# Attention phase: splitting the constant loads over several semaphores and moving the waits on them to first use

A Trainium2 kernel in raw Bass, reviewed for correctness before it was run.

## The reference

~~~python
import numpy as np
import jax
import jax.numpy as jnp
def _softmax(x, axis=-1):
    return jax.nn.softmax(x, axis=axis)
def _gelu(x):
    return jax.nn.gelu(x, approximate=True)
def _silu(x):
    return jax.nn.silu(x)
def _sigmoid(x):
    return jax.nn.sigmoid(x)
def _layernorm(x, axis=-1, eps=1e-05):
    m = jnp.mean(x, axis=axis, keepdims=True)
    v = jnp.var(x, axis=axis, keepdims=True)
    return (x - m) / jnp.sqrt(v + eps)
def _scatter_add(tgt, idx, src, axis=0):
    return tgt.at[idx].add(src)
def _segment_sum(src, seg, n):
    return jax.ops.segment_sum(src, seg, n)
kernel_name = 'mk_decoder_preln_d1_seqx_r4_1f12a7'
def setup_inputs(seed: int=0):
    np.random.seed(seed)
    _w = jnp.asarray
    def _rec_inputs():
        import jax
        import jax.numpy as jnp
        _rk = jax.random.key(seed)
        x = 7.22e-05 + 1 * jax.random.normal(jax.random.fold_in(_rk, 1), (4, 1024, 256), jnp.float32)
        _lenS = 1024 - jax.random.randint(jax.random.fold_in(_rk, 7), (4,), 0, max(1, 1024 // 4) + 1, jnp.int32)
        _lenS2 = 77 - jax.random.randint(jax.random.fold_in(_rk, 8), (4,), 0, max(1, 77 // 4) + 1, jnp.int32)
        _ctx_1024P = jax.random.normal(jax.random.fold_in(_rk, 11), (4, 16, 256), jnp.float32)
        _ctx_1024c = jax.random.dirichlet(jax.random.fold_in(_rk, 511), 0.3 * jnp.ones((16,), jnp.float32), (4, 77))
        _ctx_1024t = jnp.einsum('bsk,bkd->bsd', _ctx_1024c, _ctx_1024P)
        _ctx_1024t = _ctx_1024t * jax.lax.rsqrt(jnp.mean(jnp.square(_ctx_1024t)) + 1e-12) * 0.953939
        ctx_1024 = 4.13588e-05 + 0.999923 * (_ctx_1024t + 0.3 * jax.random.normal(jax.random.fold_in(_rk, 611), (4, 77, 256), jnp.float32))
        itok_BxS_1_4095 = jax.random.randint(jax.random.fold_in(_rk, 12), (4, 1024), 1, 1024, jnp.int32)
        return (x, ctx_1024, itok_BxS_1_4095)
    x, ctx_1024, itok_BxS_1_4095 = _rec_inputs()
    def _L0_attn_setup():
        import jax, jax.numpy as jnp
        import numpy as np
        B, L, DM, ED, N, R, K = (2, 256, 256, 512, 16, 64, 4)
        key = jax.random.key(seed)
        ks = jax.random.split(key, 8)
        s = 0.02
        x = jax.random.normal(ks[0], (B, L, DM), jnp.float32)
        in_proj_w = jax.random.normal(ks[1], (2 * ED, DM), jnp.float32) * s
        conv_w = jax.random.normal(ks[2], (ED, 1, K), jnp.float32) * 0.3
        x_proj_w = jax.random.normal(ks[3], (R + 2 * N, ED), jnp.float32) * s
        dt_proj_w = jax.random.normal(ks[4], (ED, R), jnp.float32) * R ** (-0.5)
        dt_proj_b = jax.random.uniform(ks[5], (ED,), jnp.float32, minval=-4.6, maxval=-2.3)
        A_log = jnp.log(jnp.tile(jnp.arange(1, N + 1, dtype=jnp.float32), (ED, 1)))
        D = jnp.ones((ED,), jnp.float32)
        out_proj_w = jax.random.normal(ks[6], (DM, ED), jnp.float32) * s
        return dict(x=x, in_proj_w=in_proj_w, conv_w=conv_w, x_proj_w=x_proj_w, dt_proj_w=dt_proj_w, dt_proj_b=dt_proj_b, A_log=A_log, D=D, out_proj_w=out_proj_w)
    _L0_attn_all = _L0_attn_setup()
    _L0_attn_in = {k: v for k, v in _L0_attn_all.items() if k in ('in_proj_w', 'conv_w', 'x_proj_w', 'dt_proj_w', 'dt_proj_b', 'A_log', 'D', 'out_proj_w')}
    del _L0_attn_all
    def _L0_xattn_setup():
        import jax, jax.numpy as jnp
        import numpy as np
        EMBED_DIM = 256
        NUM_HEADS = 16
        HEAD_DIM = EMBED_DIM // NUM_HEADS
        ROPE_BASE = 10000.0
        def _apply_rope(q, position_ids):
            hd = q.shape[-1]
            inv_freq = 1.0 / ROPE_BASE ** (jnp.arange(0, hd, 2, dtype=jnp.float32) / hd)
            ang = position_ids.astype(jnp.float32)[:, :, None] * inv_freq
            cos = jnp.cos(ang)[:, :, None, :]
            sin = jnp.sin(ang)[:, :, None, :]
            q1, q2 = (q[..., :hd // 2], q[..., hd // 2:])
            return jnp.concatenate([q1 * cos - q2 * sin, q2 * cos + q1 * sin], axis=-1)
        key = jax.random.key(seed)
        ks = jax.random.split(key, 12)
        B, T, M, D = (4, 512, 512, EMBED_DIM)
        query = jax.random.normal(ks[0], (B, T, D), dtype=jnp.float32)
        k_in = jax.random.normal(ks[1], (B, M, D), dtype=jnp.float32)
        v_in = jax.random.normal(ks[2], (B, M, D), dtype=jnp.float32)
        query_position_ids = jnp.sort(jax.random.randint(ks[3], (B, T), 0, 1024), axis=-1).astype(jnp.int64)
        lim = float(np.sqrt(6.0 / (D + D)))
        Wq = jax.random.uniform(ks[4], (D, D), minval=-lim, maxval=lim, dtype=jnp.float32)
        Wk = jax.random.uniform(ks[5], (D, D), minval=-lim, maxval=lim, dtype=jnp.float32)
        Wv = jax.random.uniform(ks[6], (D, D), minval=-lim, maxval=lim, dtype=jnp.float32)
        Wo = jax.random.uniform(ks[7], (D, D), minval=-lim, maxval=lim, dtype=jnp.float32)
        bq = jnp.zeros((D,), jnp.float32)
        bk = jnp.zeros((D,), jnp.float32)
        bv = jnp.zeros((D,), jnp.float32)
        bo = jnp.zeros((D,), jnp.float32)
        return dict(query=query, key=k_in, value=v_in, query_position_ids=query_position_ids, Wq=Wq, bq=bq, Wk=Wk, bk=bk, Wv=Wv, bv=bv, Wo=Wo, bo=bo)
    _L0_xattn_all = _L0_xattn_setup()
    _L0_xattn_in = {k: v for k, v in _L0_xattn_all.items() if k in ('Wq', 'bq', 'Wk', 'bk', 'Wv', 'bv', 'Wo', 'bo')}
    del _L0_xattn_all
    def _L0_ffn_setup():
        import jax, jax.numpy as jnp
        import numpy as np
        H = 256
        F = 1024
        E = 8
        TOP_K = 2
        B, S = (1, 512)
        key = jax.random.key(seed)
        k0, k1, k2, k3 = jax.random.split(key, 4)
        hidden_states = jax.random.normal(k0, (B, S, H), dtype=jnp.float32)
        gate_w = jax.random.normal(k1, (E, H), dtype=jnp.float32) * 0.02
        gate_up_w = jax.random.normal(k2, (E, 2 * F, H), dtype=jnp.float32) * 0.02
        down_w = jax.random.normal(k3, (E, H, F), dtype=jnp.float32) * 0.02
        return {'hidden_states': hidden_states, 'gate_w': gate_w, 'gate_up_w': gate_up_w, 'down_w': down_w}
    _L0_ffn_all = _L0_ffn_setup()
    _L0_ffn_in = {k: v for k, v in _L0_ffn_all.items() if k in ('gate_w', 'gate_up_w', 'down_w')}
    del _L0_ffn_all
    return {'x': x, 'ctx_1024': ctx_1024, 'itok_BxS_1_4095': itok_BxS_1_4095, 'L0_attn_in_proj_w': _L0_attn_in['in_proj_w'], 'L0_attn_conv_w': _L0_attn_in['conv_w'], 'L0_attn_x_proj_w': _L0_attn_in['x_proj_w'], 'L0_attn_dt_proj_w': _L0_attn_in['dt_proj_w'], 'L0_attn_dt_proj_b': _L0_attn_in['dt_proj_b'], 'L0_attn_A_log': _L0_attn_in['A_log'], 'L0_attn_D': _L0_attn_in['D'], 'L0_attn_out_proj_w': _L0_attn_in['out_proj_w'], 'L0_xattn_Wq': _L0_xattn_in['Wq'], 'L0_xattn_bq': _L0_xattn_in['bq'], 'L0_xattn_Wk': _L0_xattn_in['Wk'], 'L0_xattn_bk': _L0_xattn_in['bk'], 'L0_xattn_Wv': _L0_xattn_in['Wv'], 'L0_xattn_bv': _L0_xattn_in['bv'], 'L0_xattn_Wo': _L0_xattn_in['Wo'], 'L0_xattn_bo': _L0_xattn_in['bo'], 'L0_ffn_gate_w': _L0_ffn_in['gate_w'], 'L0_ffn_gate_up_w': _L0_ffn_in['gate_up_w'], 'L0_ffn_down_w': _L0_ffn_in['down_w']}
def reference(x, ctx_1024, itok_BxS_1_4095, L0_attn_in_proj_w, L0_attn_conv_w, L0_attn_x_proj_w, L0_attn_dt_proj_w, L0_attn_dt_proj_b, L0_attn_A_log, L0_attn_D, L0_attn_out_proj_w, L0_xattn_Wq, L0_xattn_bq, L0_xattn_Wk, L0_xattn_bk, L0_xattn_Wv, L0_xattn_bv, L0_xattn_Wo, L0_xattn_bo, L0_ffn_gate_w, L0_ffn_gate_up_w, L0_ffn_down_w):
    import jax
    import jax.numpy as jnp
    def _L0_attn_ref(x, in_proj_w, conv_w, x_proj_w, dt_proj_w, dt_proj_b, A_log, D, out_proj_w):
        import jax, jax.numpy as jnp
        import numpy as np
        B, L, DM, ED, N, R, K = (2, 256, 256, 512, 16, 64, 4)
        xz = jnp.einsum('bld,ed->ble', x, in_proj_w)
        xp, z = (xz[..., :ED], xz[..., ED:])
        xc = jax.lax.conv_general_dilated(xp.transpose(0, 2, 1), conv_w, window_strides=(1,), padding=[(K - 1, 0)], feature_group_count=ED, dimension_numbers=('NCH', 'OIH', 'NCH'))
        xc = jax.nn.silu(xc.transpose(0, 2, 1))
        dBC = jnp.einsum('ble,fe->blf', xc, x_proj_w)
        dt, Bm, Cm = (dBC[..., :R], dBC[..., R:R + N], dBC[..., R + N:])
        delta = jax.nn.softplus(jnp.einsum('blr,er->ble', dt, dt_proj_w) + dt_proj_b)
        A = -jnp.exp(A_log)
        dA = jnp.exp(delta[..., None] * A)
        BX = delta[..., None] * Bm[:, :, None, :] * xc[..., None]
        def comb(c1, c2):
            a1, b1 = c1
            a2, b2 = c2
            return (a1 * a2, b1 * a2 + b2)
        _, hs = jax.lax.associative_scan(comb, (dA, BX), axis=1)
        y = jnp.einsum('blen,bln->ble', hs, Cm) + D * xc
        out = jnp.einsum('ble,de->bld', y * jax.nn.silu(z), out_proj_w)
        return out
    def _L0_xattn_ref(query, key, value, query_position_ids, Wq, bq, Wk, bk, Wv, bv, Wo, bo):
        import jax, jax.numpy as jnp
        import numpy as np
        EMBED_DIM = 256
        NUM_HEADS = 16
        HEAD_DIM = EMBED_DIM // NUM_HEADS
        ROPE_BASE = 10000.0
        def _apply_rope(q, position_ids):
            hd = q.shape[-1]
            inv_freq = 1.0 / ROPE_BASE ** (jnp.arange(0, hd, 2, dtype=jnp.float32) / hd)
            ang = position_ids.astype(jnp.float32)[:, :, None] * inv_freq
            cos = jnp.cos(ang)[:, :, None, :]
            sin = jnp.sin(ang)[:, :, None, :]
            q1, q2 = (q[..., :hd // 2], q[..., hd // 2:])
            return jnp.concatenate([q1 * cos - q2 * sin, q2 * cos + q1 * sin], axis=-1)
        B, T, D = query.shape
        M = key.shape[1]
        H, hd = (NUM_HEADS, HEAD_DIM)
        scaling = 1.0 / np.sqrt(hd)
        q = (query @ Wq.T + bq).reshape(B, T, H, hd)
        k = (key @ Wk.T + bk).reshape(B, M, H, hd)
        v = (value @ Wv.T + bv).reshape(B, M, H, hd)
        q = _apply_rope(q, query_position_ids)
        scores = jnp.einsum('bthd,bmhd->bhtm', q, k) * scaling
        attn = jax.nn.softmax(scores, axis=-1)
        out = jnp.einsum('bhtm,bmhd->bthd', attn, v).reshape(B, T, D)
        return out @ Wo.T + bo
    def _L0_ffn_ref(hidden_states, gate_w, gate_up_w, down_w):
        import jax, jax.numpy as jnp
        import numpy as np
        H = 256
        F = 1024
        E = 8
        TOP_K = 2
        B, S = (1, 512)
        b, s, h = hidden_states.shape
        x = hidden_states.reshape(-1, h)
        router_logits = x @ gate_w.T
        probs = jax.nn.softmax(router_logits.astype(jnp.float32), axis=-1)
        topw, sel = jax.lax.top_k(probs, TOP_K)
        topw = topw / jnp.sum(topw, axis=-1, keepdims=True)
        topw = topw.astype(x.dtype)
        combine = jnp.sum(jax.nn.one_hot(sel, E, dtype=x.dtype) * topw[..., None], axis=1)
        gu = jnp.einsum('th,efh->etf', x, gate_up_w)
        gate, up = (gu[..., :F], gu[..., F:])
        hact = up * jax.nn.gelu(gate, approximate=False)
        expert_out = jnp.einsum('etf,ehf->eth', hact, down_w)
        out = jnp.einsum('eth,te->th', expert_out, combine)
        return out.reshape(b, s, h)
    x = x + _L0_attn_ref(_layernorm(x, axis=-1), L0_attn_in_proj_w, L0_attn_conv_w, L0_attn_x_proj_w, L0_attn_dt_proj_w, L0_attn_dt_proj_b, L0_attn_A_log, L0_attn_D, L0_attn_out_proj_w)
    x = x + _L0_xattn_ref(_layernorm(x, axis=-1), ctx_1024, ctx_1024, itok_BxS_1_4095, L0_xattn_Wq, L0_xattn_bq, L0_xattn_Wk, L0_xattn_bk, L0_xattn_Wv, L0_xattn_bv, L0_xattn_Wo, L0_xattn_bo)
    x = x + _L0_ffn_ref(_layernorm(x, axis=-1), L0_ffn_gate_w, L0_ffn_gate_up_w, L0_ffn_down_w)
    return x
_drawn_inputs = setup_inputs
def setup_inputs(seed=0):
    import zlib
    import numpy as np
    out = dict(_drawn_inputs(seed))
    spreads = {'L0_attn_D': (1.0, 0.2),
     'L0_xattn_bq': (0.0, 0.1),
     'L0_xattn_bk': (0.0, 0.1),
     'L0_xattn_bv': (0.0, 0.1),
     'L0_xattn_bo': (0.0, 0.1)}
    factors = {}
    for name, (base, spread) in spreads.items():
        noise = np.random.default_rng([zlib.crc32(name.encode()), seed]).standard_normal(out[name].shape)
        drawn = base * np.exp(spread * noise) if base else spread * noise
        out[name] = jnp.asarray(drawn.astype(out[name].dtype))
    for name, factor in factors.items():
        out[name] = (out[name] * factor).astype(out[name].dtype)
    return out
~~~

## The kernel before

This version passed the check below.

Parts that the change does not touch are left out, as marked.

~~~python
import numpy as np
import concourse.bass as bass
from concourse import mybir
from contextlib import ExitStack
F32, BF16, I32, U32 = mybir.dt.float32, mybir.dt.bfloat16, mybir.dt.int32, mybir.dt.uint32
ACT = mybir.ActivationFunctionType
ALU = mybir.AluOpType
AXX = mybir.AxisListType.X
P = 128
BANK = 512
EPS = 1e-5
EXP_LIMIT = 30.0
EXP_LN = "natural_log_exp_and_others"
SILU = "silu_and_others"
PAIRS, SINGLES = 31, 9
STEPS = PAIRS + SINGLES
W1_RING = 6
def mamba_phase(nc, x, in_w, conv_w, xproj_w, dtproj_w, dtproj_b, a_log, d_vec, out_w, ident_c, c_rows_dram, x1):
    NB, T, DM = x.shape
    ED, KC = conv_w.shape
    N = a_log.shape[1]
    R = dtproj_w.shape[0]
    KD = DM // P
    KE = ED // P
    CT = BANK
    TI = CT // P
    HALVES = T // CT
    NCH = NB * HALVES
    STEPS = N * KE
    TOTAL = NCH * STEPS
    ONE_ROW, C0, B0 = R, R + 32, R + 32 + N
    A_RING, BXT, HC = 6, 3, 4
    AHEAD, LAG = 3, 5
    TAIL = KC - 1
    G = 4
    NG = N // G
    xv = x.rearrange("b (c i p) d -> (b c) p i d", p=P, i=TI)
    x1v = x1.rearrange("b (c i p) d -> (b c) p i d", p=P, i=TI)
    with ExitStack() as ctx:
        def sb(name, shape, dt=F32):
            return ctx.enter_context(nc.sbuf_tensor(name, shape, dt))
        def sem(name):
            return ctx.enter_context(nc.semaphore(name))
# ... lines 44 to 77 left out
        ps = ctx.enter_context(nc.psum_tensor("m_ps", [P, 8, BANK], F32))
        Y, BX, J = 0, 4, 6
# ... lines 80 to 96 left out
        N_CONST = 16 * 9
        LN = 2 * TI + 2
# ... lines 99 to 120 left out
        LN_AT, AGGR_AT, EPS_AT, RSTD_AT, APPLY_AT = (51, 52, 53, 54), 56, 57, 59, 60
        XT_AT = (1, 2)
        GATE_AT = (5, 6)
        IN_AT, CONV_AT = (5, 9, 13, 17), (9, 13, 17, 21)
        D_AT = (7, 11, 15, 19)
        YT_AT = (21, 22, 23, 24)
        SILU_AT = 25
        Z_AT = (25, 27, 59, 61)
        XP_AT, BT_AT = 30, 35
        DT_AT = (36, 37, 41, 42)
        U_AT = (41, 42, 46, 48)
        UT_AT = (46, 47, 49, 51)
        OUT_AT = (51, 55)
        block = ctx.enter_context(nc.Block())
        @block.sync
        def _(sp):
            sp.dma_start(x_in[:], xv[0]).then_inc(x_loaded, 16)
            sp.dma_start(ident[:], ident_c).then_inc(w_in_loaded, 16)
            sp.dma_start(w_in[:], in_w.rearrange("(c p) e -> p c e", p=P)).then_inc(w_in_loaded, 16)
            xw = xproj_w.rearrange("(c p) f -> p c f", p=P)
            for dst, src in [(wconv[:], conv_w.rearrange("(c p) k -> p c k", p=P)),
# ... lines 142 to 146 left out
                             (w_out[:], out_w.rearrange("(c p) d -> p c d", p=P))]:
                sp.dma_start(dst, src).then_inc(consts, 16)
            def c_rows(h):
                return c_rows_dram[(h + 1) // HALVES, :, ((h + 1) % HALVES) * CT:((h + 1) % HALVES + 1) * CT]
            def load_c(h, g):
# ... lines 152 to 154 left out
                sp.dma_start(c_bc[:, g * G:(g + 1) * G, :],
                             src.unsqueeze(0).to_broadcast([P, G, CT])).then_inc(cb_loaded[g], 16)
            for h in range(-1, NCH + 1):
                has_p, has_e = h + 1 < NCH, h - 1 >= 0
# ... lines 159 to 179 left out
        def _(pool):
# ... lines 181 to 201 left out
            def pair(k):
# ... lines 203 to 211 left out
                p.tensor_tensor(hc_ring[:, k % HC, :, :], h_ring[:, n % 2, e:e + 2, :],
                                c_bc[:, n, :].unsqueeze(1).to_broadcast([P, 2, CT]), ALU.mult).then_inc(hc_done, 1)
            def slot(h, s, at, has_p, has_s, has_e):
                c = h + 1
# ... lines 216 to 220 left out
                if has_p:
                    if c == 0 and s == 0:
                        pool.wait_ge(consts, N_CONST)
                        for e in range(KE):
                            p.tensor_tensor(diag[:, e, :], ident[:], dvec[:, e:e + 1].to_broadcast([P, P]),
# ... lines 226 to 241 left out
        def _(act):
# ... lines 243 to 271 left out
            def slot(h, s, at, has_p, has_s, has_e):
# ... lines 273 to 282 left out
                if has_p:
# ... lines 284 to 287 left out
                    if c == 0 and s == XT_AT[1] + 1:
                        act.wait_ge(consts, N_CONST)
                        a.activation(negA[:], negA[:], ACT.Exp).then_inc(negA_ready, 1)
                        act.wait_ge(negA_ready, 1)
# ... lines 292 to 318 left out
                if has_p:
# ... lines 320 to 337 left out
                    for e in range(KE):
                        if s == UT_AT[e] + 1:
                            if e == 0 and c >= 2:
                                act.wait_ge(bxT_ready, STEPS * (c - 1))
                            emptying("UT", c, e, ut_done, KE * c + e + 1, uT[:, c % 2, :, e * P:(e + 1) * P],
                                     src=bank("UT", c, e).rearrange("p (i f) -> p i f", f=P))
            a.preload_act_table_set(EXP_LN)
            slots(slot)
        @block.vector
        def _(dve):
# ... lines 348 to 363 left out
            def conv(c, e, k):
                done = TAIL * (KE * c + e)
                src, tap = bank("IN", c, e), TAIL - k
                if k == 0:
                    dve.wait_ge(in_done, KE * c + e + 1)
                    if c:
                        dve.wait_ge(d_done, KE * (c - 1) + e + 1)
                    v.tensor_scalar(xc[:, e, :], src, wconv[:, e, tap:tap + 1], None, ALU.mult).then_inc(conv_step, 1)
                    if c % HALVES == 0:
                        v.tensor_copy(tail[:, e, :], src[:, CT - TAIL:CT])
                    return
                dve.wait_ge(conv_step, done + k)
                ins = v.scalar_tensor_tensor(out=xc[:, e, k:CT], in0=src[:, 0:CT - k], scalar=wconv[:, e, tap:tap + 1],
                                             in1=xc[:, e, k:CT], op0=ALU.mult, op1=ALU.add)
                if k < TAIL:
# ... lines 379 to 381 left out
            def slot(h, s, at, has_p, has_s, has_e):
# ... lines 383 to 405 left out
                if has_p:
                    if c == 0 and s == 0:
                        dve.wait_ge(consts, N_CONST)
                    for e in range(KE):
                        if CONV_AT[e] <= s < CONV_AT[e] + KC:
# ... lines 411 to 438 left out
        def _(pe):
            t = nc.tensor
            def begin(kind, c, i=0):
                if nth[kind, c, i]:
                    pe.wait_ge(emptied[bank_of[kind][i]], nth[kind, c, i])
                return bank(kind, c, i)
            def turned(out, src, done):
                for i in range(TI):
                    last = t.transpose(out[:, i * P:(i + 1) * P], src(i), ident[:])
                last.then_inc(done, 1)
            def bx(k):
# ... lines 450 to 455 left out
            def y(k):
                c, n, e = k // STEPS, k % STEPS // KE, k % KE
                pe.wait_ge(hc_done, k // 2 + 1)
                for i in range(TI):
                    if n == 0 and e == 0 and c > 0:
                        pe.wait_ge(gated, TI * (c - 1) + i + 1)
                    last = t.matmul(ps[:, Y + i, e * P:(e + 1) * P], hc_ring[:, k // 2 % HC, e % 2, i * P:(i + 1) * P],
                                    ident[:], is_transpose=True, start=(n == 0 and e == 0), stop=(n == N - 1),
                                    skip_group_check=True)
                last.then_inc(y_done, 1)
# ... lines 466 to 472 left out
            def slot(h, s, at, has_p, has_s, has_e):
# ... lines 474 to 490 left out
                if has_p:
                    if c == 0 and s == XP_AT:
                        pe.wait_ge(consts, N_CONST)
                        pe.wait_ge(blank, 1)
                    for i in range(KD):
# ... lines 496 to 557 left out
def attention_phase(nc, x1, ctx_t, pos, wq, wk, wv, wo, bq, bk, bv, bo, ident_c, head_mask_c, v_mask_c, inv_freq_c, gate_w,
                    x2, xn2, logits):
    NBR, T, DM = x1.shape
    M = ctx_t.shape[1] // NBR
    NH, HD, E = 16, 16, gate_w.shape[1]
    HP = NH // 2
    KD = DM // P
    CH = BANK
    TI = CH // P
    NC = NBR * T // CH
    CB = T // CH
    HM = HP // 2 * M
    SCALE = HD ** -0.5
    UNITS = v_mask_c.shape[1]
    ROWS = [min(P, HP * M - g * P) for g in range(UNITS)]
    REP = 3
    assert (UNITS - 1) * P % M + P <= REP * M and M - 1 + P <= REP * M
    TWO_PI = 2 * np.pi
# ... lines 576 to 578 left out
    ROUND = 1.5 * 2 ** 23
    PI_IN = 3.1415925
    HT = 2 * TI
    TOTAL = HT * NC
    HALVES = 2 * NC
    FIRST, LAST = -2 * HT, TOTAL + 2 * HT
    P_RING, T_RING = 3, 3
    START = -HT
# ... lines 587 to 589 left out
    with ExitStack() as ctx:
        def sb(name, shape, dt=F32):
            return ctx.enter_context(nc.sbuf_tensor(name, shape, dt))
        def sem(name):
            return ctx.enter_context(nc.semaphore(name))
        ident = sb("t_ident", [P, P])
        wq_sb, wk_sb, wv_sb, wo_sb = (sb(f"t_{n}", [P, KD, DM]) for n in ("wq", "wk", "wv", "wo"))
        gw_sb = sb("t_gw", [P, KD, E])
        bq_bc, bv_bc, bo_bc = (sb(f"t_{n}", [P, DM]) for n in ("bq", "bv", "bo"))
        bk_col = sb("t_bk", [P, KD])
        mask = sb("t_mask", [P, HP])
# ... lines 601 to 628 left out
        ps = ctx.enter_context(nc.psum_tensor("t_ps", [P, 8, BANK], F32))
        S_BANK, T_BANK, O_BANK, J_BANK = 0, 4, 6, 7
        angle_consts, k_consts, consts = sem("t_angle_consts"), sem("t_k_consts"), sem("t_consts")
        k_done, k_evac, k_blocks = sem("t_k_done"), sem("t_k_evac"), sem("t_k_blocks")
        v_done, v_evac, v_masked = sem("t_v_done"), sem("t_v_evac"), sem("t_v_masked")
        trig_step, sin_done = sem("t_trig_step"), sem("t_sin_done")
        x_loaded = sem("t_x_loaded")
        ln1, log1, rstd1_ready, xn_ready = sem("t_ln1"), sem("t_log1"), sem("t_rstd1_ready"), sem("t_xn_ready")
        ln2, log2, rstd2_ready, xn2_ready = sem("t_ln2"), sem("t_log2"), sem("t_rstd2_ready"), sem("t_xn2_ready")
        xt_done, q_done, qt_done = sem("t_xt_done"), sem("t_q_done"), sem("t_qt_done")
        out_done, nt_done, lg_done = sem("t_out_done"), sem("t_nt_done"), sem("t_lg_done")
        emptied = sem("t_emptied")
        rope_step, bo_added = sem("t_rope_step"), sem("t_bo_added")
        s_done, max_done, exp_done = sem("t_s_done"), sem("t_max_done"), sem("t_exp_done")
        sum_done, recip_done, norm_done = sem("t_sum_done"), sem("t_recip_done"), sem("t_norm_done")
        tr_done, tr_evac, pv_done, o_evac = sem("t_tr_done"), sem("t_tr_evac"), sem("t_pv_done"), sem("t_o_evac")
        x2_stored, xn2_kept = sem("t_x2_stored"), sem("t_xn2_kept")
        V_FILLS = NBR * UNITS // 2
        N_ANGLE, N_K, N_CONST = 16 * 2, 16 * (3 + REP * KD), 16 * 9
        LN, ROPE = 2 * TI + 1, 6
        jobs_at = [[("XT", 0, 1), ("XT", 1, 1)], [("Q", 0, 1)], [("Q", 1, 1), ("NT", 0, -2)], [("NT", 1, -2)],
                   [("LG", 0, -2)], [("OUT", 0, -1)], [("OUT", 1, -1), ("QT", 0, 1)], [("QT", 1, 1)]]
        def jobs(g):
            return [(kind, g // HT + ahead, i) for kind, i, ahead in jobs_at[g % HT] if 0 <= g // HT + ahead < NC]
        nth = {job: n for n, job in enumerate(job for g in range(FIRST, LAST) for job in jobs(g))}
        def wait_emptied(eng, kind, c, i=0):
            eng.wait_ge(emptied, nth[kind, c, i] + 1)
        def units(g):
            half, at = g // TI, g % TI
            found = [(half - 2, 4)] if at == 0 else [(half - 1, 0), (half - 1, 1)] if at == 1 else [(half - 1, at)]
            return [(h, u) for h, u in found if 0 <= h < HALVES]
        VALUES_AT = [START + n * (HT - 1) // V_FILLS for n in range(V_FILLS)]
        def step_of(g):
            return g // HT, g // TI % 2, g % TI
        def probs_of(g):
            return probs[:, g // TI % P_RING, g % TI, :].rearrange("p (h m) -> p h m", m=M)
        def scores_of(g):
            two = ps[:, S_BANK + 2 * (g % 2):S_BANK + 2 * (g % 2) + 2, 0:HM]
            return two.rearrange("p a (h m) -> p a h m", m=M)
        job_bank = ps[:, J_BANK, :]
        block = ctx.enter_context(nc.Block())
        @block.sync
        def _(sp):
            sp.dma_start(xa[:, 0, :, :], x1c[0]).then_inc(x_loaded, 16)
            for loaded, pairs in (
                    (k_consts, [(ctx_rep[:, c, :, r * M:(r + 1) * M],
                                 ctx_t[c * P:(c + 1) * P, :].rearrange("p (b m) -> p b m", m=M))
                                for c in range(KD) for r in range(REP)] +
                     [(wk_sb[:], wk.rearrange("(c p) e -> p c e", p=P)), (bk_col[:], bk), (mask[:], head_mask_c)]),
                    (angle_consts, [(pos_i[:], pos), (inv_freq[:], inv_freq_c)])):
                for dst, src in pairs:
                    sp.dma_start(dst, src).then_inc(loaded, 16)
            for dst, src in [(ident[:], ident_c), (wv_sb[:], wv.rearrange("(c p) e -> p c e", p=P)),
                             (bv_bc[:], bv.unsqueeze(0).to_broadcast([P, DM])), (v_mask[:], v_mask_c),
                             (wq_sb[:], wq.rearrange("(c p) e -> p c e", p=P)),
                             (bq_bc[:], bq.unsqueeze(0).to_broadcast([P, DM])),
                             (wo_sb[:], wo.rearrange("(c p) e -> p c e", p=P)),
                             (gw_sb[:], gate_w.rearrange("(c p) e -> p c e", p=P)),
                             (bo_bc[:], bo.unsqueeze(0).to_broadcast([P, DM]))]:
                sp.dma_start(dst, src).then_inc(consts, 16)
            for c in range(1, NC):
                sp.wait_ge(x_loaded, 16 * c)
                sp.dma_start(xa[:, c, :, :], x1c[c]).then_inc(x_loaded, 16)
            for c in range(NC):
                wait_emptied(sp, "OUT", c, 1)
                sp.dma_start(x2c[c], xa[:, c, :, :]).then_inc(x2_stored, 16)
                sp.wait_ge(xn2_ready, TI * c + TI)
                if c:
# ... lines 697 to 701 left out
        def _(pool):
            tt = nc.gpsimd.tensor_tensor
            def mask_values(b):
                for u in range(UNITS):
                    pool.wait_ge(v_evac, (b * UNITS + u) // 2 + 1)
                    v = v_all[:, b, u, :].rearrange("p (a h d) -> p a h d", a=2, d=HD)
                    tt(v, v, v_mask[:, u, :].unsqueeze(1).unsqueeze(3).to_broadcast([P, 2, HP, HD]),
                       ALU.mult).then_inc(v_masked, 1)
            def normalise(g):
                pool.wait_ge(recip_done, g + 1)
                tt(probs_of(g), probs_of(g), rtotal[:, g % 2, :].unsqueeze(2).to_broadcast([P, HP, M]),
                   ALU.mult).then_inc(norm_done, 1)
            def half(t, n):
                return t[:].rearrange("p i (h d) -> p i h d", d=HD)[:, :, :, n * HD // 2:(n + 1) * HD // 2]
            def rope(c, k):
                def table(t):
                    return t[:, c * TI:(c + 1) * TI, :].unsqueeze(2).to_broadcast([P, TI, NH, HD // 2])
                if k == 0:
                    pool.wait_ge(sin_done, 2)
                    wait_emptied(pool, "Q", c, 1)
                    wait_emptied(pool, "Q", c, 0)
                if k:
                    pool.wait_ge(rope_step, ROPE * c + k)
                if k == 2 and c:
                    pool.wait_ge(qt_done, KD * c)
                ins = (lambda: tt(rope_a[:], half(q_in, 0), table(cos_t), ALU.mult),
                       lambda: tt(rope_b[:], half(q_in, 1), table(sin_t), ALU.mult),
                       lambda: tt(half(q_rot, 0), rope_a[:], rope_b[:], ALU.subtract),
                       lambda: tt(rope_a[:], half(q_in, 1), table(cos_t), ALU.mult),
                       lambda: tt(rope_b[:], half(q_in, 0), table(sin_t), ALU.mult),
                       lambda: tt(half(q_rot, 1), rope_a[:], rope_b[:], ALU.add))[k]()
                ins.then_inc(rope_step, 1)
            pool.wait_ge(consts, 16 * 9)
            for g in range(FIRST, LAST):
                c, q = g // HT, g % HT
                if g == -2:
                    mask_values(0)
                if 0 <= g - 1 < TOTAL:
                    normalise(g - 1)
                if 0 <= c + 1 < NC and q in (3, 4, 5):
                    for k in (2 * (q - 3), 2 * (q - 3) + 1):
                        rope(c + 1, k)
                if 0 <= c < NC and q == 1:
                    pool.wait_ge(xn_ready, TI * c + TI)
                    tt(xa[:, c, :, :], xa[:, c, :, :], bo_bc[:].unsqueeze(1).to_broadcast([P, TI, DM]),
                       ALU.add).then_inc(bo_added, 1)
                if q == 0 and c >= 0 and c % CB == 0 and c // CB + 1 < NBR:
                    mask_values(c // CB + 1)
        @block.scalar
        def _(act):
# ... lines 752 to 757 left out
            def exps(g):
                act.wait_ge(max_done, g + 1)
                half = g // TI
                if half >= P_RING and g % TI == 0:
                    act.wait_ge(tr_done, UNITS * (half - P_RING) + UNITS)
                src, dst = scores_of(g), probs_of(g)
                for h in range(HP):
                    last = a.activation(dst[:, h, :], src[:, h // (HP // 2), h % (HP // 2), :], ACT.Exp,
                                        bias=nmax[:, g % 2, h:h + 1])
                last.then_inc(exp_done, 1)
# ... lines 768 to 821 left out
        def _(dve):
# ... lines 823 to 826 left out
            def angles():
                dve.wait_ge(angle_consts, N_ANGLE)
                step(v.tensor_copy(pos_f[:], pos_i[:]), 1)
                step(v.tensor_tensor(ang[:], pos_f[:].unsqueeze(2).to_broadcast([P, NC * TI, HD // 2]),
                                     inv_freq[:].unsqueeze(1).to_broadcast([P, NC * TI, HD // 2]), ALU.mult), 2)
                step(v.tensor_scalar(turns[:], ang[:], 1 / TWO_PI, ROUND, ALU.mult, ALU.add), 3)
                step(v.tensor_scalar(turns[:], turns[:], ROUND, None, ALU.subtract), 4)
# ... lines 834 to 836 left out
                step(v.tensor_scalar(ang[:], ang[:], PI_IN, -PI_IN, ALU.min, ALU.max), 8)
                step(v.scalar_tensor_tensor(out=tmp_t[:], in0=ang[:], scalar=-1.0, in1=ang[:],
                                            op0=ALU.mult, op1=ALU.min), 9)
                step(v.tensor_scalar(tmp_t[:], tmp_t[:], np.pi / 2, None, ALU.add), 10)
            def key_blocks():
                dve.wait_ge(k_consts, N_K)
                for c in range(KD):
                    dve.wait_ge(k_evac, c + 1)
                    for h in range(HP):
                        v.tensor_scalar(k_blk[:, c, :, h * M:(h + 1) * M], kT[:, c, :].rearrange("p (b m) -> p b m", m=M),
                                        mask[:, h:h + 1], None, ALU.mult).then_inc(k_blocks, 1)
            def values(f):
                dve.wait_ge(v_done, f + 1)
                v.tensor_tensor(v_all[:].rearrange("p b g d -> p (b g) d")[:, 2 * f:2 * f + 2, :],
                                ps[:, f % 4, :].rearrange("p (i d) -> p i d", d=DM),
                                bv_bc[:].unsqueeze(1).to_broadcast([P, 2, DM]), ALU.add).then_inc(v_evac, 1)
            def measure(c, i, st, chain):
                v.bn_stats(st[:, i, :], xa[:, c, i, :]).then_inc(chain, 1)
            def spread(c, st, mv, rstd, chain):
                for i in range(TI):
                    dve.wait_ge(chain, LN * c + i + 1)
                    v.bn_aggr(mv[:, i, :], st[:, i, :]).then_inc(chain, 1)
                dve.wait_ge(chain, LN * c + 2 * TI)
                v.tensor_scalar(rstd[:], mv[:, :, 1], EPS, None, ALU.add).then_inc(chain, 1)
            def apply(c, out, mv, rstd, rstd_ready, ready):
# ... lines 862 to 870 left out
                dve.wait_ge(sum_done, g + 1)
                v.reciprocal(rtotal[:, g % 2, :], total[:, g % 2, :]).then_inc(recip_done, 1)
            def maxima(g):
                dve.wait_ge(s_done, g + 1)
                if g >= 2:
                    dve.wait_ge(exp_done, g - 1)
                v.reduce_max(nmax[:, g % 2, :].rearrange("p (a h) -> p a h", a=2), scores_of(g), AXX,
                             negate=True).then_inc(max_done, 1)
            for g in range(FIRST, LAST):
                c, q = g // HT, g % HT
                if g == START:
                    angles()
                    dve.wait_ge(consts, 16 * 9)
                if g == START + 1:
                    key_blocks()
                if 0 <= g - 1 < TOTAL:
                    recip(g - 1)
                if 0 <= g + 1 < TOTAL:
                    maxima(g + 1)
                for kind, k, i in jobs(g):
                    if kind == "Q":
                        dve.wait_ge(q_done, 2 * k + i + 1)
                        if k:
                            dve.wait_ge(rope_step, ROPE * k)
                        v.tensor_tensor(q_in[:, 2 * i:2 * i + 2, :], job_bank.rearrange("p (i d) -> p i d", d=DM),
                                        bq_bc[:].unsqueeze(1).to_broadcast([P, 2, DM]), ALU.add).then_inc(emptied, 1)
                    if kind == "OUT":
                        dve.wait_ge(out_done, 2 * k + i + 1)
                        dve.wait_ge(bo_added, k + 1)
                        x = xa[:, k, 2 * i:2 * i + 2, :]
                        v.tensor_tensor(x, job_bank.rearrange("p (i d) -> p i d", d=DM), x, ALU.add).then_inc(emptied, 1)
                    if kind == "LG":
                        dve.wait_ge(lg_done, k + 1)
                        v.tensor_copy(logits[:, k * TI:(k + 1) * TI, :],
# ... lines 905 to 931 left out
        def _(pe):
            t = nc.tensor
            def keys():
                pe.wait_ge(k_consts, N_K)
                for c in range(KD):
                    for n in range(KD):
                        last = t.matmul(ps[:, c, 0:NBR * M], wk_sb[:, n, c * P:(c + 1) * P], ctx_rep[:, n, :, 0:M],
                                        start=(n == 0), stop=(n == KD - 1))
                    last.then_inc(k_done, 1)
            def values(f):
                if f == 0:
                    pe.wait_ge(k_evac, KD)
                if f >= 4:
                    pe.wait_ge(v_evac, f - 3)
                for i in range(2):
                    b, u = (2 * f + i) // UNITS, (2 * f + i) % UNITS
                    for n in range(KD):
                        last = t.matmul(ps[:, f % 4, i * DM:(i + 1) * DM],
                                        ctx_rep[:, n, b, u * P % M:u * P % M + P], wv_sb[:, n, :],
                                        start=(n == 0), stop=(n == KD - 1))
                last.then_inc(v_done, 1)
            def turned(src, done):
                for i in range(TI):
                    last = t.transpose(job_bank[:, i * P:(i + 1) * P], src(i), ident[:])
                last.then_inc(done, 1)
            def projected(i, src, w, done):
                for n in range(2):
                    tile = 2 * i + n
                    for m in range(KD):
                        last = t.matmul(job_bank[:, n * DM:(n + 1) * DM], src(m)[:, tile * P:(tile + 1) * P],
                                        w[:, m, :], start=(m == 0), stop=(m == KD - 1))
                last.then_inc(done, 1)
            def job(kind, c, i):
                if nth[kind, c, i]:
                    pe.wait_ge(emptied, nth[kind, c, i])
                if kind == "XT":
                    pe.wait_ge(xn_ready, TI * c + TI)
                    turned(lambda j: xn[:, j, i * P:(i + 1) * P], xt_done)
                if kind == "Q":
                    wait_emptied(pe, "XT", c, 1)
                    projected(i, lambda m: xnT[:, m, :], wq_sb, q_done)
                if kind == "QT":
                    pe.wait_ge(rope_step, ROPE * c + ROPE)
                    turned(lambda j: q_rot[:, j, i * P:(i + 1) * P], qt_done)
                if kind == "OUT":
                    pe.wait_ge(o_evac, 2 * c + 2)
                    projected(i, lambda m: oT[:, c % 2, m, :], wo_sb, out_done)
                if kind == "NT":
                    pe.wait_ge(xn2_ready, TI * c + TI)
                    turned(lambda j: xn2s[:, c % 2, j, i * P:(i + 1) * P], nt_done)
                if kind == "LG":
                    wait_emptied(pe, "NT", c, 1)
                    for j in range(TI):
# ... lines 985 to 998 left out
            def turn(h, u):
# ... lines 1000 to 1004 left out
                for i in range(TI):
                    last = t.transpose(ps[0:n, T_BANK + k % 2, i * P:(i + 1) * P],
                                       probs[:, h % P_RING, i, u * P:u * P + n], ident[:])
                last.then_inc(tr_done, 1)
            def times_v(h, u):
                k, n = UNITS * h + u, ROWS[u]
                b = h // 2 // CB
                pe.wait_ge(tr_evac, k + 1)
                if u == 0:
                    pe.wait_ge(v_masked, UNITS * b + UNITS)
                    if h:
                        pe.wait_ge(o_evac, h)
                t.matmul(ps[:, O_BANK, :], v_all[0:n, b, u, h % 2 * P:(h % 2 + 1) * P], pT[0:n, k % T_RING, :],
                         start=(u == 0), stop=(u == UNITS - 1)).then_inc(pv_done, 1)
            for g in range(FIRST, LAST):
                if g == START:
                    pe.wait_ge(consts, 16 * 9)
                if g == -1:
                    pe.wait_ge(v_evac, V_FILLS)
                    pe.wait_ge(k_blocks, KD * HP)
                if 0 <= g + 1 < TOTAL:
                    scores(g + 1)
                for h, u in units(g):
                    turn(h, u)
                todo = jobs(g)
                for kind, c, i in todo[:1]:
                    job(kind, c, i)
                for h, u in units(g):
                    times_v(h, u)
# ... lines 1034 to 1040 left out
def dispatch_phase(nc, logits, lower_c, token_c, expert_c, iota_c, gate_up_w, down_w, w1, w2, w1_loaded, w2_loaded,
                   tables, ids, weights, xn2, out):
    NT, E = logits.shape[1], logits.shape[2]
    TILES = ids.shape[1]
    D = out.shape[1]
    NTOK = NT * P
    TT = 4
    with ExitStack() as ctx:
        def sb(name, shape, dt=F32):
            return ctx.enter_context(nc.sbuf_tensor(name, shape, dt))
        def sem(name):
            return ctx.enter_context(nc.semaphore(name))
# ... lines 1053 to 1078 left out
        ps = ctx.enter_context(nc.psum_tensor("d_ps", [P, 3, BANK], F32))
        consts, step, shifted, counted = sem("d_consts"), sem("d_step"), sem("d_shifted"), sem("d_counted")
        exp_done, zeroed, blank = sem("d_exp_done"), sem("d_zeroed"), sem("d_blank")
        placed, is_tile_ready = sem("d_placed"), sem("d_is_tile_ready")
# ... lines 1083 to 1085 left out
        def over_e(t):
            return t[:].unsqueeze(2).to_broadcast([P, NT, E])
        def over_t(t):
            return t.unsqueeze(1).to_broadcast([P, NT, E])
        def turns(eng, body):
            n = NT // TT // 2
# ... lines 1092 to 1100 left out
        def value_at_tile(eng, t, h, a, value):
            return eng.tensor_tensor(at_tile[:, h, :, a, :], is_tile[:, h],
                                     of_turn(value, t).unsqueeze(2).to_broadcast([P, 2 * TT, TILES]), ALU.mult)
        @block.sync
        def _(sp):
            for dst, src in [(lower[:], lower_c), (token[:], token_c), (expert[:], expert_c), (iota[:], iota_c)]:
                sp.dma_start(dst, src).then_inc(consts, 16)
            sp.wait_ge(zeroed, 1)
            sp.dma_start(xn2[NTOK:NTOK + P, :], zero_rows[:]).then_inc(blank, 16)
# ... lines 1110 to 1117 left out
        def _(pool):
            nc.gpsimd.memset(zero_rows[:], 0.0).then_inc(zeroed, 1)
            nc.gpsimd.memset(ones[:], 1.0).then_inc(zeroed, 1)
            pool.wait_ge(consts, 64)
            def weights_at_tiles(t, h, first, last):
                pool.wait_ge(is_tile_ready, t + 1)
# ... lines 1124 to 1132 left out
        def _(pe):
            pe.wait_ge(consts, 64)
            pe.wait_ge(counted, 1)
            for k in range(2):
# ... lines 1137 to 1150 left out
        def _(dve):
            v = nc.vector
            n = [0]
            def then(ins):
                n[0] += 1
                ins.then_inc(step, 1)
                dve.wait_ge(step, n[0])
            dve.wait_ge(consts, 64)
            dve.wait_ge(zeroed, 2)
            then(v.reduce_max(row["m"][:], logits[:], AXX))
# ... lines 1161 to 1164 left out
            then(v.tensor_tensor(p[:], p[:], over_e(row["r"]), ALU.mult))
            def choose(src, m, i, one):
                then(v.reduce_max(row[m][:], src[:], AXX))
                then(v.tensor_tensor(cand[:], src[:], over_e(row[m]), ALU.is_equal))
                then(v.scalar_tensor_tensor(out=cand[:], in0=cand[:], scalar=-float(E), in1=over_t(expert[:, 1, :]),
                                            op0=ALU.mult, op1=ALU.add))
# ... lines 1171 to 1199 left out
            def count_passed(lo, n, ends):
                wide = [1, n, E]
                then(v.tensor_tensor(passed[:, lo:lo + n, :], iota[0:1, 0:n].unsqueeze(2).to_broadcast(wide),
                                     ends[0:1, :].unsqueeze(1).to_broadcast(wide), ALU.is_ge))
            count_passed(0, PAIRS, pend)
            count_passed(PAIRS, SINGLES, send)
# ... lines 1206 to 1225 left out
            then(v.tensor_copy(row_of[:], low_i[:]))
            v.tensor_tensor(number[:], token[:, 0:NT].unsqueeze(2).to_broadcast([P, NT, 2]), row_of[:],
                            ALU.subtract).then_inc(placed, 1)
            dve.wait_ge(placed, 1)
            def ones_and_numbers(t, h, first, last):
                if not first:
                    dve.wait_ge(listed, 2 * TT * (t - 1))
                for ones_at, of, width, ready in ((is_tile, tile_of, TILES, is_tile_ready), (is_row, row_of, P, row_ready)):
                    wide = [P, 2 * TT, width]
                    v.tensor_tensor(ones_at[:, h], iota[:, 0:width].unsqueeze(1).to_broadcast(wide),
                                    of_turn(of, t).unsqueeze(2).to_broadcast(wide), ALU.is_equal).then_inc(ready, 1)
                dve.wait_ge(is_tile_ready, t + 1)
                value_at_tile(v, t, h, 0, number).then_inc(number_ready, 1)
# ... lines 1239 to 1242 left out
def load_w1(sp, s, tables, gate_up_w, w1, w1_loaded):
    E, D = gate_up_w.shape[0], gate_up_w.shape[1]
# ... lines 1245 to 1248 left out
def experts_phase(nc, xn2, tables, ids, weights, gate_up_w, w1, w2, w1_loaded, w2_loaded, ident_c, out):
    E, D, F2 = gate_up_w.shape
    F = F2 // 2
    KD, KF = D // P, F // P
    X_RING = 3
    tiles_of = [(2 * k, 2 * k + 1) for k in range(PAIRS)] + [(2 * PAIRS + k,) for k in range(SINGLES)]
    TILES = tiles_of[-1][-1] + 1
# ... lines 1256 to 1259 left out
    with ExitStack() as ctx:
        def sb(name, shape, dt=F32):
            return ctx.enter_context(nc.sbuf_tensor(name, shape, dt))
        def sem(name):
            return ctx.enter_context(nc.semaphore(name))
        ident = sb("e_ident", [P, P])
        xg = sb("e_xg", [P, X_RING, 2, D])
        xT = sb("e_xT", [P, 2, KD, 2 * P])
# ... lines 1268 to 1270 left out
        ps = ctx.enter_context(nc.psum_tensor("e_ps", [P, 8, BANK], F32))
        Y_BANK, X_BANK = 4, 6
        consts = sem("e_consts")
        x_loaded = [sem(f"e_x_loaded{i}") for i in range(X_RING)]
        x_turned, xT_ready = sem("e_x_turned"), sem("e_xT_ready")
# ... lines 1276 to 1290 left out
        def _(pool):
            nc.gpsimd.dma_start(ident[:], ident_c).then_inc(consts, 16)
            def gather(s):
                if s >= X_RING:
# ... lines 1295 to 1361 left out
        def _(pe):
            t = nc.tensor
            pe.wait_ge(consts, 16)
            def turn_x(s):
                n = len(tiles_of[s])
# ... lines 1367 to 1412 left out
def decoder_layer(nc, a, out):
    NB, T, DM = a["x"].shape
    N = a["a_log"].shape[1]
    NTOK = NB * T
    E, F2 = a["gate_up_w"].shape[0], a["gate_up_w"].shape[2]
    NT = NTOK // P
    TILES = 2 * PAIRS + SINGLES
    c_rows = nc.dram_tensor("c_rows", (NB, N, T), F32).ap()
    x1 = nc.dram_tensor("x1", (NB, T, DM), F32).ap()
    xn2 = nc.dram_tensor("xn2", (NTOK + P, DM), F32).ap()
# ... lines 1423 to 1425 left out
    with nc.sbuf_tensor("logits", [P, NT, E], F32) as logits:
# ... lines 1427 to 1429 left out
        with nc.sbuf_tensor("tables", [1, STEPS], I32) as tables, nc.sbuf_tensor("ids", [P, TILES], U32) as ids, \
             nc.sbuf_tensor("weights", [P, TILES], F32) as weights, nc.semaphore("w2_loaded") as w2_loaded, \
             nc.sbuf_tensor("w1", [P, W1_RING, DM // P, F2], F32) as w1, \
             nc.sbuf_tensor("w2", [P, E, F2 // 2 // P, DM], F32) as w2, ExitStack() as ring:
            w1_loaded = [ring.enter_context(nc.semaphore(f"w1_loaded{i}")) for i in range(W1_RING)]
# ... lines 1435 to 1438 left out
def kernel(**inputs):
# ... lines 1440 to 1442 left out
    B, T, D = i["x"].shape
    ED, _, KC = i["L0_attn_conv_w"].shape
    N = i["L0_attn_A_log"].shape[1]
    E = i["L0_ffn_gate_w"].shape[0]
    HD = 16
    NTOK = B * T
    NT = NTOK // P
# ... lines 1450 to 1452 left out
    M = i["ctx_1024"].shape[1]
    G = -(-(P // HD) * M // P)
    v_rows = (np.arange(G) * P + np.arange(P)[:, None]) // M
    arrays = dict(
# ... lines 1457 to 1465 left out
        inv_freq=np.tile(inv_freq, (P, 1)), gate_w=i["L0_ffn_gate_w"].T,
        lower=np.stack([np.triu(np.ones((P, P), f32), 1), np.ones((P, P), f32)], 1),
        token=(np.append(np.arange(NT) * P - NTOK, NTOK) + np.arange(P)[:, None]).astype(f32),
        expert=np.tile(np.stack([e, e + E]).astype(f32), (P, 1, 1)), iota=np.tile(np.arange(P, dtype=f32), (P, 1)),
# ... lines 1470 to 1473 left out
    aps = {k: nc.dram_tensor(f"in_{k}", v.shape, mybir.dt.from_np(v.dtype), kind="ExternalInput").ap()
           for k, v in arrays.items()}
    out = nc.dram_tensor("out_0", (NTOK + P, D), F32, kind="ExternalOutput").ap()
# ... lines 1477 to 1480 left out
~~~

## The change

The attention phase used to hold PE, DVE and Pool at one wait for all nine constant loads. The change moves the identity matrix to the front of the DMA queue on its own semaphore and puts the query weights and query bias on a second one. The remaining six loads stay on `consts`. PE and DVE then wait for them in several places instead of one, so the first transposes can start before the value, output and gate weights have landed.

~~~diff
--- before.py
+++ after.py
@@ -643,8 +643,10 @@
         sum_done, recip_done, norm_done = sem("t_sum_done"), sem("t_recip_done"), sem("t_norm_done")
         tr_done, tr_evac, pv_done, o_evac = sem("t_tr_done"), sem("t_tr_evac"), sem("t_pv_done"), sem("t_o_evac")
         x2_stored, xn2_kept = sem("t_x2_stored"), sem("t_xn2_kept")
         V_FILLS = NBR * UNITS // 2
+        ident_loaded, q_consts = sem("t_ident_loaded"), sem("t_q_consts")
+        N_Q, N_CONST = 16 * 2, 16 * 6
         N_ANGLE, N_K, N_CONST = 16 * 2, 16 * (3 + REP * KD), 16 * 9
         LN, ROPE = 2 * TI + 1, 6
         jobs_at = [[("XT", 0, 1), ("XT", 1, 1)], [("Q", 0, 1)], [("Q", 1, 1), ("NT", 0, -2)], [("NT", 1, -2)],
                    [("LG", 0, -2)], [("OUT", 0, -1)], [("OUT", 1, -1), ("QT", 0, 1)], [("QT", 1, 1)]]
@@ -669,20 +671,22 @@
         block = ctx.enter_context(nc.Block())
         @block.sync
         def _(sp):
             sp.dma_start(xa[:, 0, :, :], x1c[0]).then_inc(x_loaded, 16)
+            sp.dma_start(ident[:], ident_c).then_inc(ident_loaded, 16)
             for loaded, pairs in (
                     (k_consts, [(ctx_rep[:, c, :, r * M:(r + 1) * M],
                                  ctx_t[c * P:(c + 1) * P, :].rearrange("p (b m) -> p b m", m=M))
                                 for c in range(KD) for r in range(REP)] +
                      [(wk_sb[:], wk.rearrange("(c p) e -> p c e", p=P)), (bk_col[:], bk), (mask[:], head_mask_c)]),
                     (angle_consts, [(pos_i[:], pos), (inv_freq[:], inv_freq_c)])):
                 for dst, src in pairs:
                     sp.dma_start(dst, src).then_inc(loaded, 16)
-            for dst, src in [(ident[:], ident_c), (wv_sb[:], wv.rearrange("(c p) e -> p c e", p=P)),
+            for dst, src in [(wq_sb[:], wq.rearrange("(c p) e -> p c e", p=P)),
+                             (bq_bc[:], bq.unsqueeze(0).to_broadcast([P, DM]))]:
+                sp.dma_start(dst, src).then_inc(q_consts, 16)
+            for dst, src in [(wv_sb[:], wv.rearrange("(c p) e -> p c e", p=P)),
                              (bv_bc[:], bv.unsqueeze(0).to_broadcast([P, DM])), (v_mask[:], v_mask_c),
-                             (wq_sb[:], wq.rearrange("(c p) e -> p c e", p=P)),
-                             (bq_bc[:], bq.unsqueeze(0).to_broadcast([P, DM])),
                              (wo_sb[:], wo.rearrange("(c p) e -> p c e", p=P)),
                              (gw_sb[:], gate_w.rearrange("(c p) e -> p c e", p=P)),
                              (bo_bc[:], bo.unsqueeze(0).to_broadcast([P, DM]))]:
                 sp.dma_start(dst, src).then_inc(consts, 16)
@@ -730,9 +734,9 @@
                        lambda: tt(rope_a[:], half(q_in, 1), table(cos_t), ALU.mult),
                        lambda: tt(rope_b[:], half(q_in, 0), table(sin_t), ALU.mult),
                        lambda: tt(half(q_rot, 1), rope_a[:], rope_b[:], ALU.add))[k]()
                 ins.then_inc(rope_step, 1)
-            pool.wait_ge(consts, 16 * 9)
+            pool.wait_ge(consts, N_CONST)
             for g in range(FIRST, LAST):
                 c, q = g // HT, g % HT
                 if g == -2:
                     mask_values(0)
@@ -845,8 +849,10 @@
                     for h in range(HP):
                         v.tensor_scalar(k_blk[:, c, :, h * M:(h + 1) * M], kT[:, c, :].rearrange("p (b m) -> p b m", m=M),
                                         mask[:, h:h + 1], None, ALU.mult).then_inc(k_blocks, 1)
             def values(f):
+                if f == 0:
+                    dve.wait_ge(consts, N_CONST)
                 dve.wait_ge(v_done, f + 1)
                 v.tensor_tensor(v_all[:].rearrange("p b g d -> p (b g) d")[:, 2 * f:2 * f + 2, :],
                                 ps[:, f % 4, :].rearrange("p (i d) -> p i d", d=DM),
                                 bv_bc[:].unsqueeze(1).to_broadcast([P, 2, DM]), ALU.add).then_inc(v_evac, 1)
@@ -879,17 +885,18 @@
             for g in range(FIRST, LAST):
                 c, q = g // HT, g % HT
                 if g == START:
                     angles()
-                    dve.wait_ge(consts, 16 * 9)
                 if g == START + 1:
                     key_blocks()
                 if 0 <= g - 1 < TOTAL:
                     recip(g - 1)
                 if 0 <= g + 1 < TOTAL:
                     maxima(g + 1)
                 for kind, k, i in jobs(g):
                     if kind == "Q":
+                        if k == 0 and i == 0:
+                            dve.wait_ge(q_consts, N_Q)
                         dve.wait_ge(q_done, 2 * k + i + 1)
                         if k:
                             dve.wait_ge(rope_step, ROPE * k)
                         v.tensor_tensor(q_in[:, 2 * i:2 * i + 2, :], job_bank.rearrange("p (i d) -> p i d", d=DM),
@@ -940,8 +947,9 @@
                     last.then_inc(k_done, 1)
             def values(f):
                 if f == 0:
                     pe.wait_ge(k_evac, KD)
+                    pe.wait_ge(consts, N_CONST)
                 if f >= 4:
                     pe.wait_ge(v_evac, f - 3)
                 for i in range(2):
                     b, u = (2 * f + i) // UNITS, (2 * f + i) % UNITS
@@ -968,8 +976,10 @@
                     pe.wait_ge(xn_ready, TI * c + TI)
                     turned(lambda j: xn[:, j, i * P:(i + 1) * P], xt_done)
                 if kind == "Q":
                     wait_emptied(pe, "XT", c, 1)
+                    if c == 0 and i == 0:
+                        pe.wait_ge(q_consts, N_Q)
                     projected(i, lambda m: xnT[:, m, :], wq_sb, q_done)
                 if kind == "QT":
                     pe.wait_ge(rope_step, ROPE * c + ROPE)
                     turned(lambda j: q_rot[:, j, i * P:(i + 1) * P], qt_done)
@@ -1017,9 +1027,9 @@
                 t.matmul(ps[:, O_BANK, :], v_all[0:n, b, u, h % 2 * P:(h % 2 + 1) * P], pT[0:n, k % T_RING, :],
                          start=(u == 0), stop=(u == UNITS - 1)).then_inc(pv_done, 1)
             for g in range(FIRST, LAST):
                 if g == START:
-                    pe.wait_ge(consts, 16 * 9)
+                    pe.wait_ge(ident_loaded, 16)
                 if g == -1:
                     pe.wait_ge(v_evac, V_FILLS)
                     pe.wait_ge(k_blocks, KD * HP)
                 if 0 <= g + 1 < TOTAL:
~~~

## The check

The check is the build for the chip, then a run in the instruction-level simulator with its race detector on. The run must end, and the outputs must be finite and agree with the reference within bounds. The ways it can end:

A. it passes
B. a data race: two accesses to the same memory (SBUF, PSUM or DRAM) that nothing orders, a PSUM bank conflict among them
C. a semaphore race: a wait that different increments can meet, or an increment or clear that is not ordered with a wait and can change what the wait sees
D. deadlock or hang: instructions wait on each other for ever, whether the build finds the cycle, the simulator stops, or the run times out
E. NaN or inf turns up in an output or on the way
F. wrong values: finite, but they differ from the reference by more than the check allows
G. a read of memory that was never written or still holds another tile's data, or an access out of bounds
H. the build refuses the kernel: no space, an operand or instruction that the hardware rules do not allow, or a check of the builder such as low-precision accumulation
I. the chip stops the program with an error

## The review, before the run

**`consts`: increments against waits (least trust).**
- After the change, the sync loop that increments `consts` loads `wv_sb`, `bv_bc`, `v_mask`, `wo_sb`, `gw_sb` and `bo_bc`. That is six DMAs of 16, so the semaphore ends at 96. `ident` went to `ident_loaded`; `wq_sb` and `bq_bc` went to `q_consts`.
- The waits are now written as `wait_ge(consts, N_CONST)`. The new line `N_Q, N_CONST = 16 * 2, 16 * 6` sets 96.
- The next line is unchanged: `N_ANGLE, N_K, N_CONST = 16 * 2, 16 * (3 + REP * KD), 16 * 9`. It rebinds `N_CONST` to 144 before any engine body is traced.
- All the engine functions are closures over that local, so all of them see 144. No shown line restores 96, and no shown DMA adds the missing 48.

**Effect by engine.**
- Pool: `pool.wait_ge(consts, N_CONST)` stands before its loop. Pool never runs `mask_values`, `rope`, `normalise` or the `bo` add.
- PE: it passes `ident_loaded` at `START`. It can run the XT transposes and the key projections, then stops in `values(0)` on 144.
- DVE: it stops in `values(0)` on the same wait, which precedes its wait on `v_done`.
- SP: it issues all loads, then waits in `wait_emptied(sp, "OUT", c, 1)` for an output that PE never produces.
- ACT: it runs out of work, since `max_done` and later PE results never arrive.

With `UNITS` = 5 and `V_FILLS` = 10, `VALUES_AT[0]` is `START`, so PE and DVE meet the wait early. Nothing can move `consts` past 96.

**`ident`.** Its only writer is the second DMA. PE is the only visible reader, through transposes. `pe.wait_ge(ident_loaded, 16)` at `g == START` precedes the first XT job, because jobs before g = -8 have c < 0. One DMA, one full count: safe.

**`wq_sb`, `bq_bc`.** Two DMAs give 32, and `N_Q` is 32. PE waits before the first `projected` of Q; DVE waits before its first `bq_bc` add. The guard `k == 0 and i == 0` covers the first job, and program order covers the rest. Safe.

**`bv_bc`, `wv_sb`, `v_mask`, `bo_bc`, `wo_sb`, `gw_sb`.** They are guarded by the `consts` waits in `values(0)` on DVE and PE and at the head of Pool. With 96 these would be sufficient: OUT and LG on PE follow `values(0)` in program order.

**The DVE wait removed at `START`.** Work that can now run earlier has its own guards. `angles` waits for `angle_consts`, and `key_blocks` waits for `k_consts` and `k_evac`. No shown read loses its ordering before the stop.

**`k_consts`, `angle_consts`.** REP = 3 and KD = 2 give 6 + 3 = 9 DMAs, 144 against `N_K` = 144. Angle loads are 2, or 32 against `N_ANGLE` = 32. Both unchanged and correct. The 144 in `N_K` is a coincidence and does not help `consts`.

**PSUM, shapes, numerics.** Bank assignment, the job numbering in `nth`, ring depths and arithmetic are untouched. Two more semaphores are a small addition to the 256 that the Trainium skill's overview gives per core, of which some are reserved. No operand shape changed, so a build refusal is unlikely.

**Order of failures.** A race would have to occur before the stall. Every access made before it (XT, Q, keys, key blocks, angles) has a wait, so the stall should be reported first.

Chances: A 1%, B 1%, C 1%, D 95%, E 0.5%, F 0.5%, G 0.5%, H 0.5%, I 0%.

Forecast: D.

## The result

The version deadlocked.

~~~text
DeadlockException: Deadlock detected!
simulate(): machine quiescent with 49 timeline(s) still parked — deadlock:
  core 0 I-12826: parked on SemWait { wait: SyncWait { sync_type: semaphore, id: 173, ant_name: Some("t_emptied"), wait_mode: sem_ge_imm, wait_value: Some(18), wait_reg: None }, receive_overhead_ns: 0 }
  core 0 I-12870: parked on SemWait { wait: SyncWait { sync_type: semaphore, id: 149, ant_name: Some("t_consts"), wait_mode: sem_ge_imm, wait_value: Some(144), wait_reg: None }, receive_overhead_ns: 8 }
  core 0 I-13194: parked on SemWait { wait: SyncWait { sync_type: semaphore, id: 169, ant_name: Some("t_qt_done"), wait_mode: sem_ge_imm, wait_value: Some(1), wait_reg: None }, receive_overhead_ns: 8 }
  core 0 I-13196: parked on DeviceAcquire { device: Engine { engine: Activation, component: WAIT_STAGE }, role: OTHER, parts: DeviceParts { mask: 65535, mode: 0 } }
  core 0 I-13198: parked on DeviceAcquire { device: Engine { engine: Activation, component: WAIT_STAGE }, role: OTHER, parts: DeviceParts { mask: 65535, mode: 0 } }
  core 0 I-13200: parked on DeviceAcquire { device: Engine { engine: Activation, component: WAIT_STAGE }, role: OTHER, parts: DeviceParts { mask: 65535, mode: 0 } }
  core 0 I-13202: parked on DeviceAcquire { device: Engine { engine: Activation, component: WAIT_STAGE }, role: OTHER, parts: DeviceParts { mask: 65535, mode: 0 } }
  core 0 I-13203: parked on DeviceAcquire { device: Engine { engine: Activation, component: WAIT_STAGE }, role: OTHER, parts: DeviceParts { mask: 65535, mode: 0 } }
  core 0 I-13204: parked on DeviceAcquire { device: Engine { engine: Activation, component: WAIT_STAGE }, role: OTHER, parts: DeviceParts { mask: 65535, mode: 0 } }
  core 0 I-13205: parked on DeviceAcquire { device: Engine { engine: Activation, component: WAIT_STAGE }, role: OTHER, parts: DeviceParts { mask: 65535, mode: 0 } }
  core 0 I-13206: parked on DeviceAcquire { device: Engine { engine: Activation, component: WAIT_STAGE }, role: OTHER, parts: DeviceParts { mask: 65535, mode: 0 } }
  core 0 I-14279: parked on SemWait { wait: SyncWait { sync_type: semaphore, id: 149, ant_name: Some("t_consts"), wait_mode: sem_ge_imm, wait_value: Some(144), wait_reg: None }, receive_overhead_ns: 11 }
  core 0 I-15277: parked on DeviceAcquire { device: Engine { engine: PE, component: WAIT_STAGE 
~~~

## The repair

A later version passed the same check. Against the failing version:

~~~diff
--- before.py
+++ after.py
@@ -640,19 +640,19 @@
         emptied = sem("t_emptied")
         rope_step, bo_added = sem("t_rope_step"), sem("t_bo_added")
         s_done, max_done, exp_done = sem("t_s_done"), sem("t_max_done"), sem("t_exp_done")
         sum_done, recip_done, norm_done = sem("t_sum_done"), sem("t_recip_done"), sem("t_norm_done")
         tr_done, tr_evac, pv_done, o_evac = sem("t_tr_done"), sem("t_tr_evac"), sem("t_pv_done"), sem("t_o_evac")
         x2_stored, xn2_kept = sem("t_x2_stored"), sem("t_xn2_kept")
         V_FILLS = NBR * UNITS // 2
         ident_loaded, q_consts = sem("t_ident_loaded"), sem("t_q_consts")
         N_Q, N_CONST = 16 * 2, 16 * 6
-        N_ANGLE, N_K, N_CONST = 16 * 2, 16 * (3 + REP * KD), 16 * 9
+        N_ANGLE, N_K = 16 * 2, 16 * (3 + REP * KD)
         LN, ROPE = 2 * TI + 1, 6
         jobs_at = [[("XT", 0, 1), ("XT", 1, 1)], [("Q", 0, 1)], [("Q", 1, 1), ("NT", 0, -2)], [("NT", 1, -2)],
                    [("LG", 0, -2)], [("OUT", 0, -1)], [("OUT", 1, -1), ("QT", 0, 1)], [("QT", 1, 1)]]
         def jobs(g):
             return [(kind, g // HT + ahead, i) for kind, i, ahead in jobs_at[g % HT] if 0 <= g // HT + ahead < NC]
         nth = {job: n for n, job in enumerate(job for g in range(FIRST, LAST) for job in jobs(g))}
         def wait_emptied(eng, kind, c, i=0):
             eng.wait_ge(emptied, nth[kind, c, i] + 1)
         def units(g):
~~~

## Why

**The fault.** Two adjacent lines in `attention_phase` both bind `N_CONST`:

- `N_Q, N_CONST = 16 * 2, 16 * 6` sets it to 96.
- `N_ANGLE, N_K, N_CONST = 16 * 2, 16 * (3 + REP * KD), 16 * 9` follows and sets it back to 144.

The engine bodies are defined after both lines, so every `wait_ge(consts, N_CONST)` in them asks for 144.

**The arithmetic.** In the version before, the `consts` loop issued nine DMAs, so 144 was right. The shown waits were written as the literal `16 * 9`. The change moved `ident` to `ident_loaded`, and `wq_sb` and `bq_bc` to `q_consts`. Six DMAs remain: `wv_sb`, `bv_bc`, `v_mask`, `wo_sb`, `gw_sb` and `bo_bc`. Six times 16 is 96, so the semaphore stops 48 short.

**How the message comes about.** This is not a cycle. It is a wait for increments that no instruction makes. SP issues all six loads before its own later waits, and no shown line increments `consts` after them.

- Pool meets the wait before its `for g in range(FIRST, LAST)` loop, ahead of all its work.
- DVE and PE meet it in `values(0)`.
- The message lists two parked waits on `t_consts` with value 144. Their numbers lie between SP's and Activation's, and between Activation's and PE's. If numbers follow code order, these are Pool and DVE. The text breaks off inside a PE entry, so PE's own wait is not shown.

Two other engines are held further down.

- SP is parked on `t_emptied` at 18. Counting `jobs` from `FIRST`, the chunk-0 set up to QT takes numbers 0 to 5. XT, Q and QT of chunk 1 take 6 to 11, and XT and Q of chunk 2 take 12 to 15. OUT 0 and OUT 1 of chunk 0 are 16 and 17. So 18 is `wait_emptied(sp, "OUT", 0, 1)`. The DVE increment it needs comes after DVE's `values(0)`: `VALUES_AT[0]` is -8, and this OUT job is at g = 14.
- The wait on `t_qt_done` at 1 stands just before the Activation entries. It needs PE's first QT job, which waits for `rope_step` at 6. Those increments come from Pool, after the `consts` wait it cannot pass.

The Activation entries parked on `WAIT_STAGE` are consistent with instructions queued behind that wait.

**The repair.** Its only change drops `N_CONST` and `16 * 9` from the second line. `N_CONST` then stays 96, which equals the six increments, so each of the three waits passes once all six loads have landed. This cures the fault and does not hide it: the waits remain and still cover every load on `consts`. `N_ANGLE` and `N_K` keep their values.

The rest of the change, namely the two new semaphores, the reordered loads and the moved waits, is untouched by the repair. It passes with it. Moving three loads off `consts` put 144 out of reach, but that is right once the waits ask for 96.

**Not settled.** The cut message does not show where PE stopped. The calls to `values` in the loops are left out, so the exact place of that wait among PE's and DVE's jobs at `START` is not visible.

## On a chip

It would hang on a chip as well: the code makes only 96 of the 144 counts that Pool, DVE and PE wait for, and no timing can supply the rest. The Trainium skill's page "Debugging Trainium Hangs" names unsatisfiable semaphore waits as a cause of kernel hangs, which end in an execution timeout; this was not run on a chip.

## The review in hindsight

The review was right, and the deciding step was to read past the new binding to the line below it: "It rebinds `N_CONST` to 144 before any engine body is traced." It also counted the DMAs left on `consts` and compared 96 with 144. It placed Pool before its loop, DVE in `values(0)` and SP at the OUT wait, which agrees with the message.

Two details are loose. It said that Activation "runs out of work", but the message has Activation entries parked right after a wait on `t_qt_done` at 1. That wait is for one of the "later PE results" it named, and comes from the same stall.

It also listed "XT, Q, keys, key blocks, angles" as accesses made before the stall. By its own remark that `VALUES_AT[0]` is `START`, Q and `key_blocks`, both at `START + 1`, come after the first `values` call if the left-out lines follow that list. Neither point touches the forecast.

## What to carry to other kernels

When loads are moved from one semaphore to others, recount the increments left on the old one and compare the sum with the value each wait really gets. A count held in a name must be followed to its last binding before the code that uses it runs, because a stale assignment a line below a new one wins in silence. Replacing literals by a name deserves that check even when the new binding is right.
